# A change to a kernel

A Trainium2 kernel in raw Bass. Each change is traced through the code before it is run; then its result is given, and at the end why.

## The inputs

From the reference program:

~~~python
kernel_name = 'mk_seq_postln_d1_jaxref_r4_2083a7'
~~~

The reference program's inputs, by name, type and shape:

~~~text
L0_attn_x: float32 [8, 1024, 256]
L0_attn_ln_g: float32 [256]
L0_attn_ln_b: float32 [256]
L0_attn_w_qkv: float32 [768, 256]
L0_attn_b_qkv: float32 [768]
L0_attn_w_ent: float32 [1, 256]
L0_attn_b_ent: float32 [1]
L0_attn_w_out: float32 [256, 256]
L0_attn_b_out: float32 [256]
L0_ffn_w_gate: float32 [704, 256]
L0_ffn_w_up: float32 [704, 256]
L0_ffn_w_down: float32 [256, 704]
~~~

## The kernel

This version passes the check below. Parts that the changes do not touch are left out, as marked.

~~~python
from contextlib import ExitStack
import concourse.bass as bass
from concourse import mybir
F32 = mybir.dt.float32
BF16 = mybir.dt.bfloat16
I32 = mybir.dt.int32
ALU = mybir.AluOpType
ACT = mybir.ActivationFunctionType
X = mybir.AxisListType.X
P = 128
B, S, H = 8, 1024, 256
NH, HD = 16, 16
I = 704
BLOCK = 16
TOK = B * S
QUAD = 512
TT = QUAD // P
NQ = TOK // QUAD
KH = H // P
GH = 4
NG = NH // GH
KT = S // P
NB = I // BLOCK
IT = (I + P - 1) // P
IREST = I - (IT - 1) * P
HALF = I // 2
EXP_SCALE = HD ** -0.5 / 0.1
OUT_SCALE = 0.1
MASKED = -1e30
RMAGIC = 0x5F3759DF
C_ROUND = float(2 ** 22 + 4)
MIDS = ((5.0, 1), (3.5, 2), (2.5, 1), (1.75, 2), (1.25, 1), (0.75, 1), (0.25, 1))
Q_PARTS = (0, 0, 1, 1, 0, 2)
K_PARTS = (0, 1, 0, 1, 2, 0)
ROWS = HD * len(Q_PARTS)
MROWS = 3
RING = 4
def steps_of_group():
    out = []
    for qc in range(2):
        for kt in range(TT * (qc + 1)):
            first = max(QUAD * qc, P * kt)
            out.append((qc, kt, first, QUAD * (qc + 1) - first))
    return out
def chunks_of_head():
    out = []
    for qt in range(KT):
        n = P * (qt + 1)
        for k0 in range(0, n, QUAD):
            out.append((qt, k0, min(QUAD, n - k0)))
# ... lines 51 to 57 stand in the diff
    qk_d = nc.dram_tensor("qk_parts", [B * NG, 2, 3, GH * HD, S], BF16, kind="Internal").ap()
    v_d = nc.dram_tensor("v_padded", [B * NG, P, KT, GH * 32], F32, kind="Internal").ap()
    ctx = ExitStack()
    with ctx:
        def sb(name, shape, dt=F32, c=ctx):
            return c.enter_context(nc.sbuf_tensor(name, shape, dt))
        def sem(name, c=ctx):
            return c.enter_context(nc.semaphore(name))
        ident = sb("ident", [P, P])
        identb = sb("identb", [P, P], BF16)
        future = sb("future", [P, P], BF16)
        attn = sb("attn", [P, TOK // P, H])
        wgT = sb("wgT", [P, KH, I])
        wuT = sb("wuT", [P, KH, I])
        wdT = sb("wdT", [P, IT, H])
        phases = (constants, project, attention, weights, feed_forward)
        env = dict(locals())
        constants(nc, env)
        project(nc, env)
        attention(nc, env)
        weights(nc, env)
        feed_forward(nc, env)
def wait_apart(eng, sem, value, fence):
    eng.wait_ge(sem, value)
    if not isinstance(value, int):
        eng.sem_inc(fence, 1)
def before_last(n):
    return 0 if isinstance(n, int) and n == 0 else n - 1
class Chain:
    def __init__(self, eng, sem, base=0):
        self.eng, self.sem, self.base, self.n = eng, sem, base, 0
    def link(self, ins, fence=None):
        self.n += 1
        ins.then_inc(self.sem, 1)
        if fence:
            wait_apart(self.eng, self.sem, self.base + self.n, fence)
        else:
            self.eng.wait_ge(self.sem, self.base + self.n)
def inverse_root(dve, chain, var, eps, work, r):
    v, a, bits = work
    chain.link(dve.tensor_scalar(v, var, eps, None, ALU.add))
    chain.link(dve.tensor_single_scalar(bits, v.bitcast(I32), 1, ALU.logical_shift_right))
    chain.link(dve.tensor_scalar(r.bitcast(I32), bits, -1.0, float(RMAGIC), ALU.mult, ALU.add))
    for _ in range(3):
        chain.link(dve.tensor_tensor(a, r, r, ALU.mult))
        chain.link(dve.scalar_tensor_tensor(out=a, in0=a, scalar=-0.5, in1=v, op0=ALU.mult, op1=ALU.mult))
        chain.link(dve.scalar_tensor_tensor(out=r, in0=a, scalar=1.5, in1=r, op0=ALU.add, op1=ALU.mult))
ROOT_LINKS = 3 + 3 * 3
def constants(nc, env):
    ident, identb, future = env["ident"], env["identb"], env["future"]
    with nc.semaphore("const_step") as const_step, nc.Block() as block:
        @block.gpsimd
        def _(pool):
            ch = Chain(pool, const_step)
            ch.link(pool.memset(ident[:], 0.0))
            ch.link(pool.memset(future[:], 0.0))
            ch.link(pool.affine_select(out=ident[:], in_=ident[:], compare_op=ALU.not_equal, fill=1.0, base=0,
                                       pattern=[[-1, P]], channel_multiplier=1))
            ch.link(pool.affine_select(out=future[:], in_=future[:], compare_op=ALU.is_ge, fill=MASKED, base=0,
                                       pattern=[[-1, P]], channel_multiplier=1))
            ch.link(pool.tensor_copy(identb[:], ident[:]))
def project(nc, env):
    x_q, qk_d, v_d = env["x_q"], env["qk_d"], env["v_d"]
    ident = env["ident"]
    FT = 2 * NH * HD // P
    with ExitStack() as c:
        def sb(name, shape, dt=F32):
            return c.enter_context(nc.sbuf_tensor(name, shape, dt))
        def sem(name):
            return c.enter_context(nc.semaphore(name))
        def pair(name):
            return [sem(f"{name}_{u}") for u in range(2)]
# ... lines 130 to 138 left out
        mv = sb("mv", [P, TT, 2])
# ... lines 140 to 148 left out
        ps = [c.enter_context(nc.psum_tensor(f"ps{k}", [P, QUAD], F32)) for k in range(8)]
        T_BANK, QK_BANK, V_BANK = 0, 2, 6
# ... lines 151 to 154 left out
        step = sem("step")
# ... lines 156 to 173 left out
        with nc.Block() as block:
            @block.sync
            def _(sp):
                for dst, src in ((wqk[:], env["w_qkT"].rearrange("(k p) n -> p k n", p=P)),
# ... lines 178 to 181 left out
                    sp.dma_start(dst, src).then_inc(w_in, 16)
                def load(n, i, u):
                    sp.wait_ge(xn_ready, TT * n - TT)
                    sp.dma_start(xin[:, u], x_q[bass.ds(n, 1)].rearrange("o p t h -> (o p) t h")).then_inc(x_in[u], 16)
                for u in range(2):
                    sp.dma_start(xin[:, u], x_q[u]).then_inc(x_in[u], 16)
                def stores(i):
                    for u in range(2):
                        n = 2 * i + u
                        for ft in range(FT):
                            sp.wait_ge(part3, FT * n + ft + 1)
# ... lines 193 to 198 left out
                        sp.wait_ge(v_gated, TT * (n + 1))
# ... lines 200 to 204 left out
                with sp.Fori(0, NQ // 2 - 1) as i:
                    for u in range(2):
                        sp.wait_ge(xn_ready, TT * (2 * i + u + 1))
# ... lines 208 to 211 left out
                for u in range(2):
                    sp.wait_ge(qk_out[u], 16 * QK_DMAS * NQ // 2)
                    sp.wait_ge(v_out[u], 16 * V_DMAS * NQ // 2)
            @block.vector
            def _(dve):
                links = TT + TT + ROOT_LINKS
                fence = sem("dve_fence1")
                for u in range(2):
                    dve.memset(vp[:, u, :, :, HD:HD + 1], 1.0).then_inc(filled, 1)
                    dve.memset(vp[:, u, :, :, HD + 1:], 0.0).then_inc(filled, 1)
                dve.wait_ge(w_in, 16 * 7)
                dve.wait_ge(filled, 4)
                def norm(n, i, u):
# ... lines 225 to 232 left out
                    dve.scalar_tensor_tensor(out=nmr[:, u], in0=mv[:, :, 0], scalar=-1.0, in1=rstd[:, u],
                                             op0=ALU.mult, op1=ALU.mult).then_inc(norm_ready, 1)
                    dve.wait_ge(norm_ready, n + 1)
                    assert ch.n == links
                def split(n, i, u):
                    for ft in range(FT):
                        dve.wait_ge(part1, FT * n + ft + 1)
                        if ft >= 2:
                            dve.wait_ge(part3, FT * n + ft - 1)
                        else:
                            dve.wait_ge(part3, FT * n)
                        dve.scalar_tensor_tensor(out=rest[:, ft % 2], in0=ps[QK_BANK + ft][:], scalar=bqk[:, ft:ft + 1],
                                                 in1=parts[:, u, ft, 0], op0=ALU.add, op1=ALU.subtract
                                                 ).then_inc(rest_ready, 1)
                    dve.wait_ge(v_out[u], 16 * V_DMAS * i)
                    for t in range(TT):
                        dve.wait_ge(v_ps, TT * n + t + 1)
                        dve.tensor_tensor(vp[:, u, t, :, 0:HD],
                                          ps[V_BANK + t % 2][:, 0:H].rearrange("p (h d) -> p h d", d=HD),
                                          bv[:].rearrange("p (h d) -> p h d", d=HD), ALU.add).then_inc(v_ready, 1)
                    dve.wait_ge(g_ready, TT * (n + 1))
                    ch = Chain(dve, gate_step, 2 * n)
                    ch.link(dve.tensor_scalar(gate[:, u], gate[:, u], 1.0, None, ALU.add))
                    ch.link(dve.reciprocal(gate[:, u], gate[:, u]))
                    dve.tensor_scalar(gate[:, u], gate[:, u], 0.1, 2.0, ALU.max, ALU.min).then_inc(gate_ready, 1)
# ... lines 258 to 266 left out
            def _(pool):
                fence = sem("pool_fence1")
                def norm(n, i, u):
                    pool.wait_ge(xT_ps, KH * before_last(n))
                    wait_apart(pool, norm_ready, n + 1, fence)
                    for t in range(TT):
                        pool.tensor_scalar(xn[:, u, t], xin[:, u, t], rstd[:, u, t:t + 1], nmr[:, u, t:t + 1],
                                           ALU.mult, ALU.add).then_inc(xn_ready, 1)
                def split(n, i, u):
                    for ft in range(FT):
                        wait_apart(pool, rest_ready, FT * n + ft + 1, fence)
                        pool.tensor_scalar(parts[:, u, ft, 1], rest[:, ft % 2], 1.0, 0.0, ALU.mult, ALU.add
                                           ).then_inc(part2, 1)
                        pool.wait_ge(part2, FT * n + ft + 1)
                        pool.tensor_tensor(parts[:, u, ft, 2], rest[:, ft % 2], parts[:, u, ft, 1], ALU.subtract
                                           ).then_inc(part3, 1)
# ... lines 283 to 288 left out
                for u in range(2):
                    split(NQ - 2 + u, NQ // 2 - 1, u)
            @block.scalar
            def _(act):
# ... lines 293 to 295 left out
                def turn(n, i, u):
                    for f in range(KH):
# ... lines 298 to 300 left out
                        act.activation(xnT[:, u, f], ps[T_BANK + f][:], ACT.Identity, bias=lnb[:, f:f + 1],
                                       scale=lng[:, f:f + 1]).then_inc(xT_ready, 1)
                def split(n, i, u):
                    act.wait_ge(qk_out[u], 16 * QK_DMAS * i)
                    for ft in range(FT):
                        act.wait_ge(qk_ps, FT * n + ft + 1)
                        act.activation(parts[:, u, ft, 0], ps[QK_BANK + ft][:], ACT.Identity, bias=bqk[:, ft:ft + 1]
                                       ).then_inc(part1, 1)
                    for t in range(TT):
                        act.wait_ge(v_ready, TT * n + t + 1)
                        act.activation(gate[:, u, t:t + 1], ps[V_BANK + t % 2][:, H:H + 1], ACT.Exp,
                                       bias=nbe[:], scale=-1.0).then_inc(g_ready, 1)
                    act.wait_ge(gate_ready, n + 1)
                    for t in range(TT):
                        v = vp[:, u, t, :, 0:HD]
                        act.activation(v, v, ACT.Copy, scale=gate[:, u, t:t + 1]).then_inc(v_gated, 1)
                turn(0, 0, 0)
                with act.Fori(0, NQ // 2 - 1) as i:
                    for u in range(2):
                        turn(2 * i + u + 1, i + u, 1 - u)
                        split(2 * i + u, i, u)
                turn(NQ - 1, NQ // 2 - 1, 1)
                for u in range(2):
                    split(NQ - 2 + u, NQ // 2 - 1, u)
            @block.tensor
            def _(pe):
                pe.wait_ge(w_in, 16 * 7)
                def turn(n, u):
                    pe.wait_ge(xT_ready, KH * n)
                    for f in range(KH):
                        for t in range(TT):
                            if f == 0:
                                pe.wait_ge(xn_ready, TT * n + t + 1)
                            mm = pe.transpose(ps[T_BANK + f][:, t * P:(t + 1) * P], xn[:, u, t, f * P:(f + 1) * P],
                                              ident[:])
                        mm.then_inc(xT_ps, 1)
                def products(n, u):
                    pe.wait_ge(xT_ready, KH * (n + 1))
                    for ft in range(FT):
                        pe.wait_ge(rest_ready, FT * n)
                        for k in range(KH):
                            mm = pe.matmul(ps[QK_BANK + ft][:], wqk[:, k, ft * P:(ft + 1) * P], xnT[:, u, k],
                                           start=(k == 0), stop=(k == KH - 1))
                        mm.then_inc(qk_ps, 1)
                    for t in range(TT):
                        pe.wait_ge(g_ready, TT * n if t < 2 else TT * n + t - 1)
                        for k in range(KH):
                            mm = pe.matmul(ps[V_BANK + t % 2][:, 0:H + 1], xnT[:, u, k, t * P:(t + 1) * P], wve[:, k],
                                           start=(k == 0), stop=(k == KH - 1))
                        mm.then_inc(v_ps, 1)
                turn(0, 0)
                with pe.Fori(0, NQ // 2 - 1) as i:
                    for u in range(2):
                        turn(2 * i + u + 1, 1 - u)
                        products(2 * i + u, u)
                turn(NQ - 1, 1)
                for u in range(2):
                    products(NQ - 2 + u, u)
# ... lines 359 to 367 stand in the diff
        def sem(name):
            return c.enter_context(nc.semaphore(name))
        qp = sb("qp", [P, NG, GH, S], BF16)
        kp = sb("kp", [P, NG, GH, S], BF16)
        vg = sb("vg", [P, NG, KT, GH * 32])
        pt = sb("pt", [P, RING, GH, QUAD])
        mxc = sb("mxc", [P, 2, GH, NCH])
# ... lines 375 to 385 stand in the diff
        qk_in = [sem(f"qk_in{g}") for g in range(NG)]
        v_in = [sem(f"v_in{g}") for g in range(NG)]
# ... lines 388 to 418 stand in the diff
                sp.wait_ge(ones, NG)
                for g in range(NG):
# ... lines 421 to 600 stand in the diff
    with ExitStack() as c:
        def sb(name, shape, dt=F32):
            return c.enter_context(nc.sbuf_tensor(name, shape, dt))
        def sem(name):
            return c.enter_context(nc.semaphore(name))
        W = IT * H
        raw = sb("raw", [P, 3, W])
        mag = sb("mag", [P, W])
        over = sb("over", [P, W], BF16)
        acc = sb("acc", [P, W], BF16)
        mid = sb("mid", [P, W // BLOCK])
        scale = sb("scale", [P, 3, W // BLOCK])
        ps = [c.enter_context(nc.psum_tensor(f"wps{k}", [P, QUAD], F32)) for k in range(8)]
        raw_in = sem("raw_in")
        padded = sem("padded")
        step = sem("step3")
        fp4_ready = sem("fp4_ready")
        turned = sem("turned")
        copied = sem("copied")
        widths = (IT * H, IT * H, KH * I)
        def moves():
            out = []
            for m, dst in ((0, wgT), (1, wuT)):
                for k in range(KH):
                    for n0 in (0, TT):
                        n1 = min(n0 + TT, IT)
                        out.append((m, [(n * H + k * P, P, P if n < IT - 1 else IREST) for n in range(n0, n1)],
                                    dst[:, k, n0 * P:min(n1 * P, I)], P))
            for t in range(IT):
                w = P if t < IT - 1 else IREST
                out.append((2, [(n * I + t * P, w, P) for n in range(KH)], wdT[0:w, t, :], w))
            return out
        MOVES = moves()
        with nc.Block() as block:
            @block.sync
            def _(sp):
                sp.wait_ge(padded, 2)
                for m, w in ((0, env["w_gate"]), (1, env["w_up"])):
                    v = raw[:, m].rearrange("p (n h) -> p n h", h=H)
                    sp.dma_start(v[:, 0:IT - 1], w[0:(IT - 1) * P].rearrange("(n p) h -> p n h", p=P)).then_inc(raw_in, 16)
                    sp.dma_start(v[0:IREST, IT - 1], w[(IT - 1) * P:I]).then_inc(raw_in, 16)
                sp.dma_start(raw[:, 2, 0:KH * I].rearrange("p (n i) -> p n i", i=I),
                             env["w_down"].rearrange("(n p) i -> p n i", p=P)).then_inc(raw_in, 16)
            @block.gpsimd
            def _(pool):
# ... lines 646 to 648 left out
            def _(dve):
                dve.wait_ge(raw_in, 16 * 5)
                dve.wait_ge(padded, 2)
                ch = Chain(dve, step)
                for m in range(3):
                    w, n = widths[m], widths[m] // BLOCK
                    wide = lambda v: v.rearrange("p (n o) -> p n o", o=1).to_broadcast([P, n, BLOCK])
                    src, a, s, o = (v.rearrange("p (n b) -> p n b", b=BLOCK)
                                    for v in (raw[:, m, 0:w], mag[:, 0:w], acc[:, 0:w], over[:, 0:w]))
                    sc, mi = scale[:, m, 0:n], mid[:, 0:n]
                    ch.link(dve.tensor_reduce(sc, src, X, ALU.max, apply_absolute_value=True))
                    ch.link(dve.tensor_scalar(sc, sc, 1.0 / 6.0, 1e-12, ALU.mult, ALU.max))
                    ch.link(dve.tensor_single_scalar(mag[:, 0:w].bitcast(I32), raw[:, m, 0:w].bitcast(I32), 0x7FFFFFFF,
                                                     ALU.bitwise_and))
                    for k, (middle, times) in enumerate(MIDS):
                        ch.link(dve.tensor_scalar(mi, sc, middle, None, ALU.mult))
                        ch.link(dve.tensor_tensor(s if k == 0 else o, a, wide(mi), ALU.is_gt))
                        if k and times == 1:
                            ch.link(dve.tensor_tensor(s, s, o, ALU.add))
                        elif k:
                            ch.link(dve.scalar_tensor_tensor(out=s, in0=s, scalar=float(times), in1=o, op0=ALU.mult,
# ... lines 670 to 672 left out
                    dve.tensor_tensor(src, a, wide(sc), ALU.mult).then_inc(fp4_ready, 1)
                    dve.wait_ge(fp4_ready, m + 1)
            @block.tensor
            def _(pe):
                for k, (m, srcs, dst, rows) in enumerate(MOVES):
# ... lines 678 to 680 left out
                    at = 0
                    for col, w, n in srcs:
                        mm = pe.transpose(ps[k % 8][0:w, at:at + n], raw[0:n, m, col:col + w], ident[0:n, 0:n])
                        at += n
                    mm.then_inc(turned, 1)
            @block.scalar
            def _(act):
                for k, (m, srcs, dst, rows) in enumerate(MOVES):
                    act.wait_ge(turned, k + 1)
                    act.activation(dst, ps[k % 8][0:rows, 0:sum(n for _, _, n in srcs)], ACT.Copy).then_inc(copied, 1)
def feed_forward(nc, env):
    x_q, out_q = env["x_q"], env["out_q"]
    attn, ident, wgT, wuT, wdT = (env[k] for k in ("attn", "ident", "wgT", "wuT", "wdT"))
    PADI = IT * P
    with ExitStack() as c:
        def sb(name, shape, dt=F32):
            return c.enter_context(nc.sbuf_tensor(name, shape, dt))
        def sem(name):
            return c.enter_context(nc.semaphore(name))
        def pair(name):
            return [sem(f"{name}_{u}") for u in range(2)]
# ... lines 702 to 707 left out
        mv = sb("fmv", [P, TT, 2])
# ... lines 709 to 728 left out
        psum = c.enter_context(nc.psum_tensor("psum3", [P, 8, QUAD], F32))
        GATE, UP, TURN, MIX = 0, 2, 4, 6
# ... lines 731 to 733 left out
        step = sem("fstep")
# ... lines 735 to 755 left out
        def run(eng, body):
            body(-2, 0)
            body(-1, 1)
            with eng.Fori(0, NQ // 2 - 1) as i:
                for u in range(2):
                    body(2 * i + u, u)
            body(NQ - 2, 0)
            body(NQ - 1, 1)
# ... lines 764 to 767 left out
        with nc.Block() as block:
            @block.sync
            def _(sp):
                sp.dma_start(bo[:], env["b_out"].to_broadcast([P, H])).then_inc(bo_in, 16)
                sp.dma_start(woT[:], env["w_outT"].rearrange("(k p) n -> p k n", p=P)).then_inc(wo_in, 16)
                def body(n, u):
                    a, b, last = flags(n)
                    if a:
                        if not isinstance(n, int) or n >= 0:
                            sp.wait_ge(x2_ready, TT * (n + 1))
                        sp.dma_start(xres[:, u], x_q[bass.ds(n + 2, 1)].rearrange("o p t h -> (o p) t h")
                                     ).then_inc(x_in[u], 16)
                    if last:
                        sp.wait_ge(out_ready, TT * (n + 1))
# ... lines 782 to 784 left out
                for u in range(2):
                    sp.wait_ge(stored[u], 16 * NQ // 2)
            @block.tensor
            def _(pe):
                pe.wait_ge(wo_in, 16)
                def turn_xq(m):
# ... lines 791 to 794 left out
                    for f in range(KH):
                        for t in range(TT):
                            mm = pe.transpose(psum[:, MIX + f, t * P:(t + 1) * P],
                                              xq[:, t * H + f * P:t * H + (f + 1) * P], ident[:])
                        mm.then_inc(xqT_ps, 1)
                def turn_attn(m):
# ... lines 801 to 804 left out
                    for f in range(KH):
                        for t in range(TT):
                            mm = pe.transpose(psum[:, TURN + f, t * P:(t + 1) * P], an[:, t, f * P:(f + 1) * P], ident[:])
                        mm.then_inc(aT_ps, 1)
                def project_out(m):
                    pe.wait_ge(aT_ready, 2 * (m + 1))
                    pe.wait_ge(xqT_ready, 2 * m)
                    for p in range(2):
                        for t in (2 * p, 2 * p + 1):
                            for k in range(KH):
                                mm = pe.matmul(psum[:, MIX + p, (t % 2) * H:(t % 2 + 1) * H], aT[:, k, t * P:(t + 1) * P],
                                               woT[:, k], start=(k == 0), stop=(k == KH - 1))
                        mm.then_inc(op_ps, 1)
                def gate_up(m, t):
                    pe.wait_ge(xqT_ready, 2 * (m + 1))
                    pe.wait_ge(h_ready, TT * m + t)
                    for bank, w in ((GATE, wgT), (UP, wuT)):
                        for half in range(2):
                            for k in range(KH):
                                mm = pe.matmul(psum[:, bank + half, 0:HALF], xqT[:, k, t * P:(t + 1) * P],
                                               w[:, k, half * HALF:(half + 1) * HALF], start=(k == 0), stop=(k == KH - 1))
                    mm.then_inc(gu_ps, 1)
                def turn_h(m, t, u, a):
# ... lines 828 to 831 left out
                    for k in range(IT):
                        mm = pe.transpose(psum[:, TURN + k // TT, (k % TT) * P:(k % TT + 1) * P],
                                          hq[:, u, t, k * P:(k + 1) * P], ident[:])
                    mm.then_inc(hT_ps, 1)
                def down(m, t, a):
# ... lines 837 to 844 left out
                    for k in range(IT):
                        rows = P if k < IT - 1 else IREST
                        mm = pe.matmul(psum[:, MIX + t % 2, 0:H], hT[0:rows, t % 2, k * P:(k + 1) * P], wdT[0:rows, k],
                                       start=(k == 0), stop=(k == IT - 1))
                    mm.then_inc(d_ps, 1)
                def body(n, u):
                    a, b, last = flags(n)
# ... lines 852 to 867 left out
            def _(act):
# ... lines 869 to 871 left out
                def take_attn(m):
                    wait_apart(act, aT_ps, 2 * m, fence)
                    act.activation(an[:], attn[:, bass.ds(TT * m, TT)], ACT.Copy).then_inc(an_ready, 1)
                def size_h(n, t):
                    m = TT * (n + 1) + t
                    act.wait_ge(hy_ready, m + 1)
                    act.activation(hm[:, t % 2], h[:, t % 2], ACT.Abs, scale=C_ROUND).then_inc(hm_ready, 1)
                def body(n, u):
                    a, b, last = flags(n)
                    if a:
                        take_attn(n + 2)
                    if b:
                        for f in range(KH):
                            act.wait_ge(xqT_ps, 2 * (n + 1) + f + 1)
                            act.wait_ge(gu_ps, TT * (n + 1))
                            act.activation(xqT[:, f], psum[:, MIX + f], ACT.Copy).then_inc(xqT_ready, 1)
                    if a:
                        for f in range(KH):
                            act.wait_ge(aT_ps, 2 * (n + 2) + f + 1)
                            act.wait_ge(op_ps, 2 * (n + 2))
                            act.activation(aT[:, f], psum[:, TURN + f], ACT.Copy).then_inc(aT_ready, 1)
                    for t in range(TT):
# ... lines 894 to 900 left out
                        if a and t == 1:
                            act.wait_ge(xy_ready, n + 3)
                            act.activation(xm[:], xy[:], ACT.Abs, scale=C_ROUND).then_inc(xm_ready, 1)
                        if b and t:
                            size_h(n, t - 1)
                        if last:
# ... lines 907 to 909 left out
                            act.activation(hT[:, t % 2], psum[:, TURN:TURN + 2].rearrange("p a c -> p (a c)")[:, 0:PADI],
                                           ACT.Copy).then_inc(hT_ready, 1)
# ... lines 912 to 921 left out
            def _(pool):
# ... lines 923 to 926 left out
                def body(n, u):
                    a, b, last = flags(n)
# ... lines 929 to 931 left out
                    if a:
                        if isinstance(n, int) and n < 0:
                            pool.wait_ge(x_in[u], 16)
                        else:
                            pool.wait_ge(x_in[u], 16 * (n // 2 + 2) if isinstance(n, int) else 8 * (n - u) + 32)
# ... lines 937 to 939 left out
                        pool.tensor_tensor(blocks(xy[:]),
                                           attn[:, bass.ds(TT * (n + 2), TT)].rearrange("p t (k b) -> p (t k) b", b=BLOCK),
                                           spread(xi[:], NXB), ALU.mult).then_inc(xy_ready, 1)
# ... lines 943 to 971 left out
            def _(dve):
                fence = sem("dve_fence3")
                ALINKS = 2 * TT + ROOT_LINKS + 2 + 1
                BLINKS = TT * (2 + 1)
                CLINKS = 2 * TT + ROOT_LINKS
                def body(n, u):
                    a, b, last = flags(n)
                    base = ALINKS * min(n + 2, NQ) + BLINKS * min(max(n + 1, 0), NQ) + CLINKS * max(n, 0) \
# ... lines 980 to 1002 left out
                    if a:
                        dve.wait_ge(xr_ready, TT * (n + 3))
                        for p in range(2):
                            dve.wait_ge(op_ps, 2 * (n + 2) + p + 1)
                            dst = xres[:, u, 2 * p:2 * p + 2]
# ... lines 1008 to 1077 left out
~~~

## The check

Each version is built for the chip and then run in the instruction-level simulator with its race detector on. The run must end, and the outputs must be finite and agree with the reference within bounds. A version can fail by a data race, a semaphore race, a deadlock, NaN or inf, wrong values, a read of memory that it has not written, or a refusal by the build. The simulator fills memory that was never written with NaN and refuses most reads of bytes that still belong to an earlier tile.

## Change 1, to the kernel above

~~~diff
--- before.py
+++ after.py
@@ -51,7 +51,19 @@
     return out
 STEPS = steps_of_group()
 CHUNKS = chunks_of_head()
-NSTEP, NCH = len(STEPS), len(CHUNKS)
+NSTEP = len(STEPS)
+NCH = len(CHUNKS)
+assert NCH == NSTEP
+EARLY = 2
+def order_of_chunks():
+    left = list(range(NCH))
+    out = []
+    for slot in range(NCH):
+        w = STEPS[(slot - EARLY) % NSTEP][3]
+        out.append(next(c for c in left if CHUNKS[c][2] == w))
+        left.remove(out[-1])
+    return out
+ORDER = order_of_chunks()
 def build(nc, x, w_qkT, w_veT, b_qk, b_v, b_ent, ln_g, ln_b, w_outT, b_out, w_gate, w_up, w_down, out):
     x_q = x.rearrange("b s h -> (b s) h").rearrange("(n t p) h -> n p t h", p=P, t=TT)
     out_q = out.rearrange("b s h -> (b s) h").rearrange("(n t p) h -> n p t h", p=P, t=TT)
@@ -359,9 +371,11 @@
 def attention(nc, env):
     qk_d, v_d = env["qk_d"], env["v_d"]
     attn, ident, identb, future = (env[k] for k in ("attn", "ident", "identb", "future"))
-    PAIRS = GH // 2
-    UNITS = NSTEP * PAIRS
-    GCH = NCH * GH
+    EXPS = NSTEP * GH
+    PIECES = NCH * GH
+    BANKS = 3
+    assert EXPS % BANKS == 0 and PIECES % BANKS == 0
+    TURN0, TURN1 = TT + 2, 2
     with ExitStack() as c:
         def sb(name, shape, dt=F32):
             return c.enter_context(nc.sbuf_tensor(name, shape, dt))
@@ -375,11 +389,11 @@
         mtop = sb("mtop", [P, GH, KT // 2])
         mneg = sb("mneg", [P, GH * KT])
         mrest = sb("mrest", [GH * KT, P])
-        mT = sb("mT", [GH * KT, 3, P], BF16)
+        mT = sb("mT", [GH * KT, MROWS, P], BF16)
         oT = sb("oT", [P, 2, QUAD])
         rsum = sb("rsum", [P, TT, GH])
-        MX = [c.enter_context(nc.psum_tensor(f"mx{k}", [P, QUAD], F32)) for k in range(2)]
-        ST = [c.enter_context(nc.psum_tensor(f"st{k}", [P, 2, QUAD], F32)) for k in range(2)]
+        MX = [c.enter_context(nc.psum_tensor(f"mx{k}", [P, QUAD], F32)) for k in range(BANKS)]
+        ST = [c.enter_context(nc.psum_tensor(f"st{k}", [P, QUAD], F32)) for k in range(BANKS)]
         OO = c.enter_context(nc.psum_tensor("oo", [P, QUAD], F32))
         MISC = c.enter_context(nc.psum_tensor("misc", [P, QUAD], F32))
         ones = sem("ones")
@@ -388,31 +402,50 @@
         m_in = [sem(f"m_in{g}") for g in range(NG)]
         piece_ps = sem("piece_ps")
         piece_max = sem("piece_max")
-        step = sem("step2")
+        neg_step = sem("neg_step")
+        split_step = sem("split_step")
+        sum_step = sem("sum_step")
         mneg_ready = sem("mneg_ready")
         mT_ps = sem("mT_ps")
         mT_ready = sem("mT_ready")
         st_ps = sem("st_ps")
-        exp_done = [sem(f"exp_done{k}") for k in range(2)]
-        pv_done = [sem(f"pv_done{k}") for k in range(RING)]
-        o_ps = sem("o_ps")
+        exp_done = sem("exp_done")
+        pv_done = sem("pv_done")
         o_ready = sem("o_ready")
         oT_ps = sem("oT_ps")
         attn_ready = sem("attn_ready")
-        BESIDE = [GCH * (s + 1) // (NSTEP - 1) - GCH * s // (NSTEP - 1) if s < NSTEP - 1 else 0 for s in range(NSTEP)]
-        assert sum(BESIDE) == GCH
+        def run(eng, group):
+            group(0, 0, 2)
+            with eng.Fori(0, B - 1) as b:
+                for k in range(1, NG + 1):
+                    group(b, k, 2)
+            for k in range(1, NG):
+                group(B - 1, k, min(2, NG - 1 - k))
+        def groups(b, k, each, plus=0):
+            return b * (NG * each) + (k * each + plus)
+        def pieces_before(b, k, plus=0):
+            return (b + 1) * (NG * PIECES) + ((k - NG) * PIECES + plus)
+        def rounds(b, k, each):
+            return b * each + (k // NG + 1) * each
+        def first(b, k):
+            return isinstance(b, int) and b == 0 and k == 0
+        def beside(k, s, left):
+            ahead, slot = divmod(s + EARLY, NSTEP)
+            return (k + ahead + 1, slot) if left > ahead else None
         with nc.Block() as block:
             @block.sync
             def _(sp):
-                def loads(m, g):
+                def loads(b, k):
+                    g = k % NG
                     for dst, parts, w in ((qp, Q_PARTS, 0), (kp, K_PARTS, 1)):
                         for r, part in enumerate(parts):
-                            src = qk_d[bass.ds(NG * m + g, 1), w, part].rearrange("o (j d) t -> (o d) j t", d=HD)
+                            src = qk_d[bass.ds(groups(b, k, 1), 1), w, part].rearrange("o (j d) t -> (o d) j t", d=HD)
                             sp.dma_start(dst[r * HD:(r + 1) * HD, g], src).then_inc(qk_in[g], 16)
-                    sp.dma_start(vg[:, g], v_d[bass.ds(NG * m + g, 1)].rearrange("o p t c -> (o p) t c")
+                    sp.dma_start(vg[:, g], v_d[bass.ds(groups(b, k, 1), 1)].rearrange("o p t c -> (o p) t c")
                                  ).then_inc(v_in[g], 16)
-                def maxima(m, g):
-                    sp.wait_ge(mT_ready, NG * m + g + 1)
+                def maxima(b, k):
+                    g = k % NG
+                    sp.wait_ge(mT_ready, groups(b, k, 1, 1))
                     for r in range(MROWS):
                         sp.dma_start(qp[ROWS + r:ROWS + r + 1, g].rearrange("o j (t q) -> o (j t) q", q=P),
                                      mT[:, r, :]).then_inc(m_in[g], 16)
@@ -421,180 +454,186 @@
                     loads(0, g)
                 maxima(0, 0)
                 with sp.Fori(0, B - 1) as b:
-                    for g in range(NG):
-                        maxima(b if g < NG - 1 else b + 1, (g + 1) % NG)
-                        sp.wait_ge(pv_done[RING - 1], NSTEP // RING * (NG * b + g + 1))
-                        loads(b + 1, g)
-                for g in range(NG - 1):
-                    maxima(B - 1, g + 1)
+                    for k in range(NG):
+                        maxima(b, k + 1)
+                        sp.wait_ge(pv_done, groups(b, k + 1, NSTEP, RING))
+                        loads(b, k + NG)
+                for k in range(1, NG):
+                    maxima(B - 1, k)
             @block.tensor
             def _(pe):
-                def piece(m, g, k):
-                    j, ch = k % GH, k // GH
+                def piece(b, k, slot, j):
+                    g, i = k % NG, GH * slot + j
+                    ch = ORDER[slot]
                     qt, k0, w = CHUNKS[ch]
-                    n = GCH * (NG * m + g) + k
-                    if k == 0:
-                        pe.wait_ge(qk_in[g], 16 * 12 * (m + 1))
-                    if isinstance(n, int) and n < 2:
-                        pass
-                    else:
-                        pe.wait_ge(piece_max, n - 1)
+                    if i == 0:
+                        pe.wait_ge(qk_in[g], rounds(b, k, 16 * 2 * len(Q_PARTS)))
+                    pe.wait_ge(piece_max, pieces_before(b, k, i + 1))
                     diag = k0 + w == P * (qt + 1)
-                    mm = pe.matmul(MX[k % 2][:, 0:w], qp[0:ROWS, g, j, qt * P:(qt + 1) * P],
+                    mm = pe.matmul(MX[i % BANKS][:, 0:w], qp[0:ROWS, g, j, qt * P:(qt + 1) * P],
                                    kp[0:ROWS, g, j, k0:k0 + w], start=True, stop=not diag)
                     if diag:
-                        mm = pe.matmul(MX[k % 2][:, w - P:w], identb[:], future[:], start=False, stop=True)
+                        mm = pe.matmul(MX[i % BANKS][:, w - P:w], identb[:], future[:], start=False, stop=True)
                     mm.then_inc(piece_ps, 1)
-                def turn_maxima(n, first=False):
-                    pe.wait_ge(mneg_ready, n + 1)
-                    if not first:
-                        pe.wait_ge(attn_ready, 2 * n - 1)
+                def turn_maxima(b, k):
+                    pe.wait_ge(mneg_ready, groups(b, k, 1, 1))
+                    if not first(b, k):
+                        pe.wait_ge(attn_ready, groups(b, k, 2))
                     pe.transpose(MISC[0:GH * KT, 0:P], mneg[:], ident[:]).then_inc(mT_ps, 1)
-                def scores(m, g, s):
+                def scores(b, k, s, j):
                     qc, kt, q0, w = STEPS[s]
+                    g, i = k % NG, GH * s + j
+                    if i == 0:
+                        pe.wait_ge(m_in[g], rounds(b, k, 16 * MROWS))
+                    pe.wait_ge(exp_done, groups(b, k, EXPS, i + 1))
+                    bank = ST[i % BANKS]
+                    diag = q0 == kt * P
+                    mm = pe.matmul(bank[:, 0:w], kp[0:ROWS + MROWS, g, j, kt * P:(kt + 1) * P],
+                                   qp[0:ROWS + MROWS, g, j, q0:q0 + w], start=True, stop=not diag)
+                    if diag:
+                        mm = pe.matmul(bank[:, 0:P], future[:], identb[:], start=False, stop=True)
+                    mm.then_inc(st_ps, 1)
+                def sums(b, k, s):
+                    qc, kt, q0, w = STEPS[s]
+                    g = k % NG
                     if s == 0:
-                        pe.wait_ge(m_in[g], 16 * MROWS * (m + 1))
-                    for hp in range(PAIRS):
-                        v = PAIRS * s + hp
-                        pe.wait_ge(exp_done[hp], NSTEP * (NG * m + g) + s)
-                        for jj in range(2):
-                            mm = pe.matmul(ST[hp][:, jj, 0:w], kp[0:ROWS + MROWS, g, 2 * hp + jj, kt * P:(kt + 1) * P],
-                                           qp[0:ROWS + MROWS, g, 2 * hp + jj, q0:q0 + w], start=True,
-                                           stop=(q0 != kt * P))
-                            if q0 == kt * P:
-                                mm = pe.matmul(ST[hp][:, jj, 0:P], future[:], identb[:], start=False, stop=True)
-                        mm.then_inc(st_ps, 1)
-                def sums(m, g, s):
-                    qc, kt, q0, w = STEPS[s]
-                    n = NG * m + g
-                    if s == 0:
-                        pe.wait_ge(v_in[g], 16 * (m + 1))
+                        pe.wait_ge(v_in[g], rounds(b, k, 16))
                     if kt == 0:
-                        pe.wait_ge(o_ready, 2 * n + qc)
-                    for hp in range(PAIRS):
-                        pe.wait_ge(exp_done[hp], NSTEP * n + s + 1)
+                        pe.wait_ge(o_ready, groups(b, k, 2, qc + 1))
+                    pe.wait_ge(exp_done, groups(b, k, EXPS, BANKS + GH * (s + 1)))
                     at = q0 - QUAD * qc
                     last = kt == TT * (qc + 1) - 1
                     for j in range(GH):
                         mm = pe.matmul(OO[32 * j:32 * j + 32, at:at + w], vg[:, g, kt, 32 * j:32 * j + 32],
                                        pt[:, s % RING, j, 0:w], start=(kt == 0), stop=last)
-                    mm.then_inc(pv_done[s % RING], 1)
-                def turn_sums(n, qc, after_maxima):
-                    pe.wait_ge(o_ready, 2 * n + qc + 1)
-                    pe.wait_ge(attn_ready, 2 * n + qc)
-                    if after_maxima:
-                        pe.wait_ge(mT_ready, n + 2)
+                    mm.then_inc(pv_done, 1)
+                def turn_sums(b, k, qc):
+                    pe.wait_ge(o_ready, groups(b, k, 2, qc + 2))
+                    pe.wait_ge(attn_ready, groups(b, k, 2, qc + 1))
+                    pe.wait_ge(mT_ready, groups(b, k, 1, qc + 1))
                     for t in range(TT):
                         mm = pe.transpose(MISC[:, t * P:(t + 1) * P], oT[:, qc, t * P:(t + 1) * P], ident[:])
                     mm.then_inc(oT_ps, 1)
-                def group(m, g, nxt):
-                    n = NG * m + g
-                    k = 0
+                def group(b, k, left):
                     for s in range(NSTEP):
-                        scores(m, g, s)
-                        if nxt:
-                            for _ in range(BESIDE[s]):
-                                piece(nxt[0], nxt[1], k)
-                                k += 1
-                        if s >= 1:
-                            sums(m, g, s - 1)
-                        if s == TT + 2:
-                            turn_sums(n, 0, False)
-                    if nxt:
-                        turn_maxima(n + 1)
-                    sums(m, g, NSTEP - 1)
-                    turn_sums(n, 1, bool(nxt))
-                for k in range(GCH):
-                    piece(0, 0, k)
-                turn_maxima(0, first=True)
-                with pe.Fori(0, B - 1) as b:
-                    for g in range(NG):
-                        group(b, g, (b, g + 1) if g < NG - 1 else (b + 1, 0))
-                for g in range(NG):
-                    group(B - 1, g, (B - 1, g + 1) if g < NG - 1 else None)
+                        at = beside(k, s, left)
+                        for j in range(GH):
+                            scores(b, k, s, j)
+                            if at:
+                                piece(b, *at, j)
+                        if s:
+                            sums(b, k, s - 1)
+                        elif not first(b, k):
+                            sums(b, k - 1, NSTEP - 1)
+                        if s == TURN1 and not first(b, k):
+                            turn_sums(b, k - 1, 1)
+                        if s == TURN0:
+                            turn_sums(b, k, 0)
+                        if s == NSTEP - EARLY and left:
+                            turn_maxima(b, k + 1)
+                pe.sem_inc(pv_done, RING)
+                pe.sem_inc(mT_ps, 1)
+                for i in range(PIECES):
+                    piece(0, 0, i // GH, i % GH)
+                turn_maxima(0, 0)
+                for i in range(EARLY * GH):
+                    piece(0, 1, i // GH, i % GH)
+                run(pe, group)
+                sums(B - 1, NG - 1, NSTEP - 1)
+                pe.wait_ge(o_ready, 2 * B * NG + 1)
+                for t in range(TT):
+                    mm = pe.transpose(MISC[:, t * P:(t + 1) * P], oT[:, 1, t * P:(t + 1) * P], ident[:])
+                mm.then_inc(oT_ps, 1)
             @block.scalar
             def _(act):
-                def group(m, g):
-                    n = NG * m + g
+                def take(b, k, qc):
+                    s = TT - 1 if qc == 0 else NSTEP - 1
+                    act.wait_ge(pv_done, groups(b, k, NSTEP, RING + s + 1))
+                    if not first(b, k):
+                        act.wait_ge(oT_ps, groups(b, k, 2, qc - 1))
+                    act.activation(oT[:, qc], OO[:], ACT.Copy).then_inc(o_ready, 1)
+                def group(b, k, left):
                     for s, (qc, kt, q0, w) in enumerate(STEPS):
-                        act.wait_ge(pv_done[s % RING], NSTEP // RING * n + s // RING)
-                        for hp in range(PAIRS):
-                            act.wait_ge(st_ps, UNITS * n + PAIRS * s + hp + 1)
-                            act.activation(pt[:, s % RING, 2 * hp:2 * hp + 2, 0:w], ST[hp][:, :, 0:w], ACT.Exp,
-                                           scale=EXP_SCALE).then_inc(exp_done[hp], 1)
-                with act.Fori(0, B) as b:
-                    for g in range(NG):
-                        group(b, g)
+                        act.wait_ge(pv_done, groups(b, k, NSTEP, s + 1))
+                        for j in range(GH):
+                            i = GH * s + j
+                            act.wait_ge(st_ps, groups(b, k, EXPS, i + 1))
+                            act.activation(pt[:, s % RING, j, 0:w], ST[i % BANKS][:, 0:w], ACT.Exp,
+                                           scale=EXP_SCALE).then_inc(exp_done, 1)
+                        if s == TT:
+                            take(b, k, 0)
+                        if s == 0 and not first(b, k):
+                            take(b, k - 1, 1)
+                act.sem_inc(exp_done, BANKS)
+                act.sem_inc(o_ready, 1)
+                run(act, group)
+                take(B - 1, NG - 1, 1)
             @block.gpsimd
             def _(pool):
                 for g in range(NG):
                     pool.memset(kp[ROWS:ROWS + MROWS, g], 1.0).then_inc(ones, 1)
             @block.vector
             def _(dve):
-                MLINKS, FLINKS = 5, 1
-                def pieces(m, g, ks):
-                    n = NG * m + g
-                    for k in ks:
-                        j, ch = k % GH, k // GH
-                        w = CHUNKS[ch][2]
-                        dve.wait_ge(piece_ps, GCH * n + k + 1)
-                        dve.tensor_reduce(mxc[:, g % 2, j, ch:ch + 1], MX[k % 2][:, 0:w], X, ALU.max
-                                          ).then_inc(piece_max, 1)
-                def maxima(m, g, ch):
-                    n = NG * m + g
-                    h = KT // 2
-                    dve.wait_ge(piece_max, GCH * (n + 1))
-                    dve.wait_ge(mT_ps, n)
+                half = KT // 2
+                def piece(b, k, slot, j):
+                    g, i = k % NG, GH * slot + j
+                    ch = ORDER[slot]
+                    dve.wait_ge(piece_ps, pieces_before(b, k, i + 1))
+                    dve.tensor_reduce(mxc[:, g % 2, j, ch:ch + 1], MX[i % BANKS][:, 0:CHUNKS[ch][2]], X, ALU.max
+                                      ).then_inc(piece_max, 1)
+                def negate(b, k):
+                    g = k % NG
+                    ch = Chain(dve, neg_step, groups(b, k, 2))
+                    dve.wait_ge(piece_max, pieces_before(b, k + 1, BANKS))
+                    dve.wait_ge(mT_ps, groups(b, k, 1, 1))
                     mv = mneg[:].rearrange("p (j t) -> p j t", j=GH)
-                    two = mxc[:, g % 2, :, h:].rearrange("p j (t a) -> p j t a", a=2)
+                    two = mxc[:, g % 2, :, half:].rearrange("p j (t a) -> p j t a", a=2)
                     ch.link(dve.tensor_tensor(mtop[:], two[:, :, :, 0], two[:, :, :, 1], ALU.max))
-                    ch.link(dve.tensor_scalar(mv[:, :, 0:h], mxc[:, g % 2, :, 0:h], -1.0, None, ALU.mult))
-                    dve.tensor_scalar(mv[:, :, h:], mtop[:], -1.0, None, ALU.mult).then_inc(mneg_ready, 1)
-                    dve.wait_ge(mT_ps, n + 1)
-                    dve.wait_ge(m_in[(g - 1) % NG], 16 * MROWS * (m + 1 if g else m))
+                    ch.link(dve.tensor_scalar(mv[:, :, 0:half], mxc[:, g % 2, :, 0:half], -1.0, None, ALU.mult))
+                    dve.tensor_scalar(mv[:, :, half:], mtop[:], -1.0, None, ALU.mult).then_inc(mneg_ready, 1)
+                def split(b, k):
+                    ch = Chain(dve, split_step, groups(b, k, 3))
+                    dve.wait_ge(mT_ps, groups(b, k, 1, 2))
+                    if not first(b, k):
+                        dve.wait_ge(m_in[(k - 1) % NG], rounds(b, k - 1, 16 * MROWS))
                     src = MISC[0:GH * KT, 0:P]
                     ch.link(dve.tensor_copy(mT[:, 0, :], src))
                     ch.link(dve.tensor_tensor(mrest[:], src, mT[:, 0, :], ALU.subtract))
                     ch.link(dve.tensor_copy(mT[:, 1, :], mrest[:]))
                     dve.tensor_tensor(mT[:, 2, :], mrest[:], mT[:, 1, :], ALU.subtract).then_inc(mT_ready, 1)
-                def take(n, qc):
-                    s = TT - 1 if qc == 0 else NSTEP - 1
-                    dve.wait_ge(pv_done[s % RING], NSTEP // RING * n + s // RING + 1)
-                    dve.tensor_copy(oT[:, qc], OO[:]).then_inc(o_ready, 1)
-                def finish(m, g, qc, ch):
-                    n = NG * m + g
-                    dve.wait_ge(oT_ps, 2 * n + qc + 1)
+                def finish(b, k, qc):
+                    g = k % NG
+                    dve.wait_ge(oT_ps, groups(b, k, 2, qc + 1))
                     o4 = MISC[:].rearrange("p (t j c) -> p t j c", t=TT, j=GH)
-                    ch.link(dve.reciprocal(rsum[:], o4[:, :, :, HD]))
-                    dst = attn[:, bass.ds(KT * m + TT * qc, TT), g * GH * HD:(g + 1) * GH * HD]
+                    Chain(dve, sum_step, groups(b, k, 2, qc)).link(dve.reciprocal(rsum[:], o4[:, :, :, HD]))
+                    dst = attn[:, bass.ds(b * KT + (k // NG * KT + TT * qc), TT), g * GH * HD:(g + 1) * GH * HD]
                     dve.tensor_tensor(dst.rearrange("p t (j d) -> p t j d", d=HD), o4[:, :, :, 0:HD],
                                       rsum[:].rearrange("p t (j o) -> p t j o", o=1).to_broadcast([P, TT, GH, HD]),
                                       ALU.mult).then_inc(attn_ready, 1)
-                def group(m, g, nxt):
-                    n = NG * m + g
-                    base = MLINKS * (n + 1) + 2 * FLINKS * n
-                    f1 = Chain(dve, step, base)
-                    k = 0
+                def group(b, k, left):
                     for s in range(NSTEP):
-                        if nxt:
-                            pieces(nxt[0], nxt[1], range(k, k + BESIDE[s]))
-                            k += BESIDE[s]
-                        if s == TT:
-                            take(n, 0)
-                        if s == TT + 2:
-                            finish(m, g, 0, f1)
-                    if nxt:
-                        maxima(nxt[0], nxt[1], f1)
-                        assert f1.n == MLINKS + FLINKS
-                    take(n, 1)
-                    finish(m, g, 1, f1)
-                pieces(0, 0, range(GCH))
-                maxima(0, 0, Chain(dve, step, 0))
-                with dve.Fori(0, B - 1) as b:
-                    for g in range(NG):
-                        group(b, g, (b, g + 1) if g < NG - 1 else (b + 1, 0))
-                for g in range(NG):
-                    group(B - 1, g, (B - 1, g + 1) if g < NG - 1 else None)
+                        at = beside(k, s, left)
+                        if at:
+                            for j in range(GH):
+                                piece(b, *at, j)
+                        if s == TURN1 and not first(b, k):
+                            finish(b, k - 1, 1)
+                        if s == TURN0:
+                            finish(b, k, 0)
+                        if left and s == NSTEP - EARLY - 1:
+                            negate(b, k + 1)
+                        if left and s == NSTEP - EARLY:
+                            split(b, k + 1)
+                dve.sem_inc(piece_max, BANKS)
+                dve.sem_inc(attn_ready, 1)
+                for i in range(PIECES):
+                    piece(0, 0, i // GH, i % GH)
+                negate(0, 0)
+                split(0, 0)
+                for i in range(EARLY * GH):
+                    piece(0, 1, i // GH, i % GH)
+                run(dve, group)
+                finish(B - 1, NG - 1, 1)
 def weights(nc, env):
     ident = env["ident"]
     wgT, wuT, wdT = env["wgT"], env["wuT"], env["wdT"]
~~~

### Trace

**Step 1. Hunks in order.**
- Constants: `NSTEP` and `NCH` are split, and `ORDER` permutes the chunks by width with `EARLY = 2`.
- Head of `attention`: `EXPS`, `PIECES`, `BANKS = 3`, and the turn slots `TURN0 = 6`, `TURN1 = 2`.
- Memory: `MX` becomes three banks and `ST` three one-bank tensors; `mT` is only renamed in shape.
- Semaphores: `exp_done` and `pv_done` become single, `o_ps` goes, and `step` splits into three. Index helpers and `run` are added.
- Sync queue: loads and maxima are indexed by `(b, k)`.
- - Tensor queue: pieces run two slots ahead; the last `sums` and `turn_sums(…, 1)` of a group move into the next group; a hand-written tail is added.
- Scalar queue: one exp per head, and it now copies `OO` to `oT`.
- Vector queue: `negate`, `split`, `finish`, with priming increments.

**Step 2. Do `ORDER` and the PSUM space hold?** `STEPS` widths are 512,384,256,128 and then 512×5,384,256,128, which is 12 entries. `CHUNKS` widths are 128,256,384,512,512,128,512,256,512,384,512,512, also 12. Each has six of 512 and two of each other width, so every `next(...)` finds a chunk and both asserts hold (48 % 3 = 0). Banks: 3 + 3 + `OO` + `MISC` = 8, exactly the eight 2 KiB banks of the Trainium skill's PSUM page. `mxc` is still indexed by `ch`, so `negate` sees the old layout.

**Step 3. Are all groups visited?** Let n = 4b + k. `run` does n = 0, then b = 0..6 with k = 1..4 (n = 1..28), then n = 29..31 with `left` = 2, 1, 0. `beside` gives slots 2..11 of group n+1 for s = 0..9, and slots 0,1 of n+2 for s = 10,11. The prologues supply all of group 0 and slots 0,1 of group 1. With `left` = 1 only n+1 is finished; with `left` = 0 nothing is added. The counts close at 32 × 48 on both queues.

**Step 4. Bank reuse in `MX`, `ST`, `pt`.**
- Piece N waits for `piece_max` ≥ N+1. With 3 primed, reduce N−3 brings it to 3 + N − 2 = N+1, which frees bank N % 3.
- Score N waits for `exp_done` ≥ N+1 by the same sum.
- Exp of step S waits for `pv_done` ≥ S+1; with 4 primed that is `sums` of S−4, the prior user of the ring slot.
- `sums` waits for 48n + 3 + 4(s+1), which is all four exps of its step.

Each of these semaphores has increments from one engine only, so no foreign increment can fill a wait.

**Step 5. `OO` and `oT`.** `o_ready` starts at 1, and `take(n, qc)` brings it to 2n+qc+2. `sums` at kt = 0 waits for 2n+qc+1, the previous take. `take(n, 1)` waits for `pv_done` ≥ 12n+16, all twelve sums. It overwrites `oT[:, qc]` after `oT_ps` ≥ 2n+qc−1, the transpose that read the previous group's half. ScalarE reading PSUM is legal, and these waits keep it off PE's bank.

**Step 6. Is there a cycle?** At the group boundary PE runs `scores(n, 0)` and then `sums(n−1, 11)`; ACT runs exp 0 and then `take(n−1, 1)`; PE's `sums(n, 0)` comes a step later. At s = 4, `take(n, 0)` needs `sums(n, 3)`, issued in that PE step, and `sums(n, 4)` needs the take one step later. At s = 9 DVE negates; at s = 10 both queues do their pieces before `turn_maxima` and `split`. The sync queue does `maxima(n+1)` before waiting for `pv_done` of n, and `scores(n+1, 0)` precedes that group's last `sums`. No cycle appears.

**Step 7. Loads.** `loads(b, k + NG)` waits for 12(n+1)+4, so every reader of `qp`, `kp`, `vg` of group n is past. The largest DRAM index is 24 + 7 = 31. `rounds` yields batch + 1, matching the twelve, three and one DMAs per round. `mT` is rewritten only after `m_in` of group n−1 reaches its full count.

**Step 8. Chains.** `neg_step` has two links from base 2n, `split_step` three from 3n, and `sum_step` one from 2n+qc. `mneg` is rewritten after `mT_ps` ≥ n+1, i.e. after transpose n−1 with one primed. `split` waits for n+2. These agree.

**Step 9. `MISC`, the bank shared by three writers on PE.** `attn_ready` starts at 1 and `finish(n, qc)` brings it to 2n+qc+2.
- `turn_sums(n, 0)` waits for 2n+1, the `finish(n−1, 1)` read, and for `mT_ready` n+1, `split(n)`.
- `turn_sums(n, 1)` waits for 2n+2, `finish(n, 0)`, and `mT_ready` n+2, `split(n+1)`.
- `turn_maxima(n+1)` waits for 2n+2, `finish(n, 0)`.

Inside `run` every write of `MISC` is therefore after the last DVE read.

**Step 10. The tail write of `MISC`.** The last turn does not call `turn_sums`. It has only `pe.wait_ge(o_ready, 2 * B * NG + 1)`, i.e. 65, and then `pe.transpose(MISC[:, t * P:(t + 1) * P], oT[:, 1, ...` four times. The previous reader of the bank is `finish(31, 0)`, whose reciprocal and `tensor_tensor` both read `MISC`; its completion is `attn_ready` = 64. Does anything else order it?

PE in group 31 waits for `attn_ready` 62 at s = 2 and 63 at s = 6; 63 is `finish(30, 1)`. After that `left` = 0, so there are no pieces with `piece_max` and no `turn_maxima`. What remains is `exp_done` and `o_ready`, both from ACT. ACT's waits are `st_ps`, `pv_done` and `oT_ps` ≥ 62, all from PE. The 65th `o_ready` comes from `take(31, 1)`, which depends on PE alone. No path leads from DVE's `finish(31, 0)` to the tail transposes.

So DVE's reads of `MISC` and PE's writes of the same bytes are unordered. The block removed had `pe.wait_ge(attn_ready, 2 * n + qc)` for this turn (63 with the old unprimed count), and the tail has no counterpart. Five steps of PE work usually separate the two in time, but that is no semaphore. The PSUM page demands a guard per bank and quadrant.

**Step 11. Rest of the tail.** The final `finish` waits for `oT_ps` ≥ 64, which the tail supplies. `oT[:, 1]` is ready at 65. `split(31)` is covered by `mT_ready` ≥ 32 in `turn_sums(30, 1)`. The `rsum` rewrite stays on one in-order queue, but no wait orders it after the read in `finish(31, 0)`. Nothing further turns up.

**Step 12. Weighing.** Arithmetic, space, order and progress all close, and values would probably come out right given the usual timing. The fault is the unguarded write of `MISC` at the end of the tensor queue against `finish(31, 0)` on the vector engine. It is unordered on every schedule, so a detector that goes by ordering should report it. The forecast is a data race; the remaining doubt is whether the detector needs an actual overlap in time.

Verdict before the run: it fails with a data race (chance of passing: 14 in 100).

### Result

The version failed with a data race.

~~~text
PsumBankConflict: PSUM bank conflict (core 0): PE WRITE(misc) and the earlier DVE READ(misc) both use PSUM bank 7, partitions 0-31, and nothing orders them: the earlier instruction is DVE instruction #2402 and engine PE is only synchronized with DVE instructions through #2400.
Prior Instruction I-7993 : DVE TensorTensor wait:S[sum_step]>=63 out=[dt.float32@attn_set+14528:[[16384, 128], [256, 4], [1, 64]]] in=[dt.float32@misc_set:[[512, 128], [32, 16], [1, 16]], dt.float32@rsum_set:[[16, 128], [1, 16], [0, 16]]] op=AluOpType.mult  update:S[attn_ready]++1
Current Instruction I-5092 :  PE Matmult wait:S[o_ready]>=65 out=[dt.float32@misc_set:[[512, 128], [1, 128]]] in=[dt.float32@ident_set:[[128, 128], [1, 128]], dt.float32@oT_set+512:[[1024, 128], [1, 128]]] start_tensor_calc=True stop_tensor_calc=True is_transpose=True tile_size=(128, 128) tile_position=(0, 0) 
~~~

## Trying a fix

Step 10 names this fault. PE's `MISC` write waits only for `o_ready` 65; DVE #2402, the multiply of `finish(31, 0)`, still reads bank 7, while PE is synchronized only through #2400. The tail needs `attn_ready` at 64, that multiply's increment. The in-loop `MISC` writes already carry such waits.

~~~diff
--- before.py
+++ after.py
@@ -542,4 +542,5 @@
                 sums(B - 1, NG - 1, NSTEP - 1)
                 pe.wait_ge(o_ready, 2 * B * NG + 1)
+                pe.wait_ge(attn_ready, 2 * B * NG)
                 for t in range(TT):
                     mm = pe.transpose(MISC[:, t * P:(t + 1) * P], oT[:, 1, t * P:(t + 1) * P], ident[:])
~~~

`attn_ready` is primed with 1 and gains 64 increments; `finish(31, 0)` brings it to 64, so all earlier DVE reads of `MISC` precede the tail. That finish needs only `oT_ps` 63 from PE's slot 6, so no cycle forms. The 65th increment follows the tail transposes and cannot race the wait. No space is added. What remains is a fault the stop hid in the last finish, later phases or values, which seems unlikely. Chance of passing: 92 in 100.

The patched version passed the check.

The run confirms that one wait on `attn_ready` ≥ 64 cures the fault and that no second fault lay behind it in the check; the patched version was not run on a chip. It adds no more order than needed: only the chance that the tail transposes overlap `finish(31, 0)` goes, and both use `MISC`. The rest of the change stands, and the code shows no other place to mend.

## Why change 1 failed

The rule is in the message and in the Trainium skill's PSUM page: accesses by two engines to one bank and quadrant need a semaphore between them. Before the change, `turn_sums` made this turn too, and its `pe.wait_ge(attn_ready, 2 * n + qc)`, 63 unprimed, protected it. The fault is real on a chip: an overlap in time raises `PSUM_COLLISION` and spoils reads. Whether the two would overlap there was not run.

The trace in hindsight. The forecast was right. Step 10 decided it and holds: it found 63 as PE's last `attn_ready` wait and 64 as the value needed, and showed that ACT's path to `o_ready` 65 passes through PE alone. The result settles the doubt left in step 12: the detector reports missing order. "Values would probably come out right" there is a guess about timing, not run. Step 11 found no wait behind the `rsum` rewrite; in the patched version the `attn_ready` wait orders it by semaphore.

To carry over. When a loop's last turn is written out by hand after software pipelining, compare its waits one by one with those of the helper it replaces, above all the wait for the last reader of a shared PSUM bank.
